# A change to a kernel

A Trainium2 kernel in raw Bass. Each change is traced through the code before it is run; then its result is given, and at the end why.

## The inputs

From the reference program:

~~~python
kernel_name = 'mk_hybrid_d2_jaxref_r8_0ae144'
~~~

The reference program's inputs, by name, type and shape:

~~~text
L0_attn_a_hidden_states: float32 [8, 256, 256]
L0_attn_a_Wq: float32 [2048, 256]
L0_attn_a_Wk: float32 [2048, 256]
L0_attn_a_Wv: float32 [2048, 256]
L0_attn_a_Wg: float32 [2048, 256]
L0_attn_a_Wo: float32 [256, 2048]
L0_attn_a_Ws1: float32 [16, 256]
L0_attn_a_Ws2: float32 [1024, 16]
L0_attn_a_bs2: float32 [1024]
L0_attn_a_g_norm_weight: float32 [128]
L0_attn_b_norm_w: float32 [256]
L0_attn_b_in_proj_w: float32 [3072, 256]
L0_attn_b_in_proj_b: float32 [3072]
L0_attn_b_conv_w: float32 [1536, 1, 4]
L0_attn_b_conv_b: float32 [1536]
L0_attn_b_x_proj_w: float32 [3096, 1536]
L0_attn_b_x_proj_b: float32 [3096]
L0_attn_b_A_log: float32 [24]
L0_attn_b_log2_alpha_base: float32 [24]
L0_attn_b_log2_beta: float32 [24]
L0_attn_b_surprise_ema: float32 [24]
L0_attn_b_out_proj_w: float32 [256, 1536]
L0_attn_b_out_proj_b: float32 [256]
L0_attn_b_res_gate: float32 [1]
L0_ffn_w_gate_up: float32 [2048, 256]
L0_ffn_w_proj: float32 [256, 1024]
L1_attn_a_qkv: float32 [256, 768]
L1_attn_a_o_proj: float32 [256, 256]
L1_attn_a_gamma: float32 [256]
L1_attn_a_beta: float32 [256]
L1_attn_b_w_q: float32 [256, 2048]
L1_attn_b_w_kv: float32 [256, 1024]
L1_attn_b_w_dense: float32 [2048, 256]
L1_ffn_gate_w: float32 [64, 256]
L1_ffn_w1: float32 [64, 176, 256]
L1_ffn_w2: float32 [64, 256, 176]
L1_ffn_w3: float32 [64, 176, 256]
L1_ffn_sw1: float32 [352, 256]
L1_ffn_sw2: float32 [256, 352]
L1_ffn_sw3: float32 [352, 256]
~~~

## The kernel

This version passes the check below. Parts that the changes do not touch are left out, as marked.

~~~python
from contextlib import ExitStack
import concourse.bass as bass
from concourse import mybir
F32 = mybir.dt.float32
BF16 = mybir.dt.bfloat16
F32R = mybir.dt.float32r
U32 = mybir.dt.uint32
I32 = mybir.dt.int32
ALU = mybir.AluOpType
ACT = mybir.ActivationFunctionType
AX = mybir.AxisListType
P = 128
# ... lines 13 to 27 left out
    def wait(self, n):
        self.engine.wait_ge(self.sem, self.base + n)
# ... lines 30 to 43 left out
def pipelined(engine, rounds, step, per_round=None, steps=None):
# ... lines 45 to 75 left out
class SharedParts:
    def __init__(self, sync, gate_up, project, tanh, hidden, add, y_added, rounds, tiles, chunks):
        self.sync, self.gate_up, self.project, self.tanh = sync, gate_up, project, tanh
        self.hidden, self.add, self.y_added = hidden, add, y_added
        self.rounds, self.tiles, self.chunks = rounds, tiles, chunks
# ... lines 81 to 220 left out
def wait(engine, sem, value):
    if not (isinstance(value, int) and value <= 0):
        engine.wait_ge(sem, value)
# ... lines 224 to 297 left out
def attn_a_block(nc, g, a, s, w, wo, ws2, s1, cos, sin, tri, stri):
# ... lines 299 to 308 left out
    qT, kT = ring("qT", 2, [P, 2, SEQ]), ring("kT", 2, [P, 2, SEQ])
# ... lines 310 to 312 left out
    og, sqo = s.sb("og", [P, 2, TPB, DA]), s.sb("sqo", [P, 2, TPB, DA])
    ogT = s.sb("ogT", [P, 2, SEQ])
    nmax, esum, ers = (s.sb(n, [P, TPB, 2]) for n in ("nmax", "esum", "ers"))
    oss, osse, orstd = (s.sb(n, [P, 2, TPB]) for n in ("oss", "oss_eps", "orstd"))
    eps_o = s.sb("eps_o", [P, 2, TPB])
    minus_half = g.minus_half[:, 0:2 * TPB].rearrange("p (u t) -> p u t", u=2)
    Q, K = (s.ps(n, [P, 2, SEQ]) for n in ("Q", "K"))
    VG = s.ps("VG", [P, 2, 2, DA])
    SC = s.ps("SC", [P, 2, 4, P])
    O = s.ps("O", [P, 2, TPB, DA])
    S = s.ps("S", [P, TPB, P])
    Y = s.ps("Y", [P, 512])
    T = Y[:, 0:SEQ]
    (x_high, x_low, w_high, w_low) = (s.sem(n) for n in ("x_high", "x_low", "w_high", "w_low"))
    w_staged = [s.sem(f"w_staged{i}") for i in two]
    slots_out, q_out, k_out, vg_out, sc_out, ok_out, sums_out, esT_out, qvT_out, w2_out, o_out, ogT_out, y_out = (
        s.sem(n) for n in ("slots_out", "q_out", "k_out", "vg_out", "sc_out", "ok_out", "sums_out", "esT_out", "qvT_out",
                           "w2_out", "o_out", "ogT_out", "y_out"))
    clipped, q_roped, k_roped, gs_kept, sc_masked, nmax_ready, enz_ready, qv_ready, w2_masked, og_ready, y_added = (
        s.sem(n) for n in ("clipped", "q_roped", "k_roped", "gs_kept", "sc_masked", "nmax_ready", "enz_ready", "qv_ready",
                           "w2_masked", "og_ready", "y_added"))
    es_ready, vg_kept, esT_kept, ex_ready, qvT_kept, oss_ready, ogT_kept = (
        s.sem(n) for n in ("es_ready", "vg_kept", "esT_kept", "ex_ready", "qvT_kept", "oss_ready", "ogT_kept"))
    eps_set, osse_ready, rstd_ready, dve_steps = (s.sem(n) for n in ("eps_set", "osse_ready", "rstd_ready", "dve_steps"))
    rounds = BATCH * PAIRS
    CHUNKS = PAIR_W // P
    assert CHUNKS == BATCH
    def run(step):
        for n in range(-1, rounds + 2):
            step(n, n + 1 < rounds, 0 <= n < rounds, 0 <= n - 1 < rounds, 0 <= n - 2 < rounds)
    with nc.Block() as block:
        @block.sync
        def _(sp):
            for c in range((PAIRS - 1) * CHUNKS):
                wait(sp, w_low, c - 1)
                at_ = PAIR_W + c * P
                sp.dma_start(stage[c % 2][:], a["w_qkvg"][:, at_:at_ + P].rearrange("(k p) n -> p k n", p=P)).then_inc(w_staged[c % 2], 16)
        @block.tensor
        def _(pe):
            mm, tr = nc.tensor.matmul, nc.tensor.transpose
            PARTS = ((0, 0), (1, 0), (0, 1))
            x = (xh, xl)
            def step(n, front, mid, late, last_):
                m = n + 1
                pr, b = m // BATCH, m % BATCH
                t0 = b * SEQ
                def slots():
                    wait(pe, enz_ready, m)
                    for t in range(TPB):
                        last = mm(S[:, t, :], s1[:, t0 + t * P:t0 + (t + 1) * P], ws2[:, pr * 2 * MA:(pr + 1) * 2 * MA],
                                  start=True, stop=True)
                    last.then_inc(slots_out, 1)
                def project(out, at_, done):
                    for c in two:
                        for k in range(KD):
                            for i, j in PARTS:
                                last = mm(out[:, c, :], w[j][:, pr % 2, k, at_ + c * P:at_ + (c + 1) * P],
                                          x[i][:, k, t0:t0 + SEQ], start=(k + i + j == 0), stop=(k == KD - 1 and j == 1))
                    last.then_inc(done, 1)
                def project_q():
                    if pr == 0:
                        pe.wait_ge(x_low, m + 1)
                    wait(pe, q_roped, m)
                    wait(pe, w_low, pr * CHUNKS)
                    project(Q, 0, q_out)
                def project_k():
                    wait(pe, k_roped, m)
                    project(K, 2 * P, k_out)
                def project_vg(t):
                    wait(pe, vg_kept, 2 * m + t)
                    wait(pe, gs_kept, 2 * m + t)
                    for k in range(KD):
                        for i, j in PARTS:
                            last = mm(VG[:].rearrange("p a u d -> p (a u d)"), x[i][:, k, t0 + t * P:t0 + (t + 1) * P],
                                      w[j][:, pr % 2, k, 4 * P:8 * P], start=(k + i + j == 0), stop=(k == KD - 1 and j == 1))
                    last.then_inc(vg_out, 1)
                def sum_slots():
                    pe.wait_ge(es_ready, m + 1)
                    e = es[m % 2][:].rearrange("p t u m -> p t (u m)")
                    mm(S[:, 0, :], g.upper[:], e[:, 0, :], start=True, stop=True)
# ... lines 393 to 400 stand in the diff
                def scores():
                    pe.wait_ge(q_roped, n + 1)
                    pe.wait_ge(k_roped, n + 1)
                    wait(pe, w2_masked, n - 1)
                    q_, k_ = qT[n % 2], kT[n % 2]
                    for c in two:
                        for u in two:
                            r = slice(u * MA, (u + 1) * MA)
                            mm(SC[:, u, 0:2, :], k_[r, c, 0:P], q_[r, c, :], start=(c == 0), stop=(c == 1), skip_group_check=True)
                    for c in two:
                        for u in two:
                            r = slice(u * MA, (u + 1) * MA)
                            last = mm(SC[:, u, 2, :], k_[r, c, P:SEQ], q_[r, c, P:SEQ], start=(c == 0), stop=(c == 1), skip_group_check=True)
                    last.then_inc(sc_out, 1)
                def by_slots(out, blocks, rhs):
                    mm(out[0], blocks[:, 0, :], rhs[0], start=True, stop=True, skip_group_check=True)
                    mm(out[1], blocks[:, 1, :], rhs[0], start=True, stop=False, skip_group_check=True)
                    return mm(out[1], blocks[:, 2, :], rhs[1], start=False, stop=True, skip_group_check=True)
                def ok():
                    pe.wait_ge(sc_masked, n + 1)
                    for u in two:
                        last = by_slots([SC[:, u, 3, t * MA:(t + 1) * MA] for t in range(TPB)], at[:, u],
                                        [es[n % 2][:, t, u, :] for t in range(TPB)])
                    last.then_inc(ok_out, 1)
# ... lines 425 to 430 stand in the diff
                def weights2():
                    pe.wait_ge(qvT_kept, n)
                    pe.wait_ge(esT_kept, n)
                    if mid:
                        pe.wait_ge(nmax_ready, n + 1)
                    e, q_ = esT[(n - 1) % 3], qvT[(n - 1) % 2]
                    for u in two:
                        r = slice(u * MA, (u + 1) * MA)
                        mm(SC[:, u, 0:2, :], e[r, 0:P], q_[r, :], start=True, stop=True, skip_group_check=True)
                    for u in two:
                        r = slice(u * MA, (u + 1) * MA)
                        last = mm(SC[:, u, 2, :], e[r, P:SEQ], q_[r, P:SEQ], start=True, stop=True, skip_group_check=True)
                    last.then_inc(w2_out, 1)
                def outputs():
                    pe.wait_ge(w2_masked, n)
                    pe.wait_ge(vg_kept, 2 * n)
                    wait(pe, og_ready, n - 1)
                    for u in two:
                        last = by_slots([O[:, u, t, :] for t in range(TPB)], w2[:, u],
                                        [v[(n - 1) % 3][:, t, u, :] for t in range(TPB)])
                    last.then_inc(o_out, 1)
# ... lines 452 to 458 stand in the diff
                            last = tr(Y[:, i * P:(i + 1) * P], og[:, u, t, :], g.ident[:])
                    last.then_inc(ogT_out, 1)
                def project_out():
                    pe.wait_ge(ogT_kept, n - 1)
                    h = ((n - 2) // BATCH) * 2
                    for u in two:
                        for t in range(TPB):
                            last = mm(Y[:, t * D:(t + 1) * D], ogT[:, u, t * P:(t + 1) * P], wo[:, h + u, :],
                                      start=(u + t == 0), stop=(u == 1), skip_group_check=True)
                    last.then_inc(y_out, 1)
                if front:
                    slots()
                    project_q()
# ... lines 472 to 477 stand in the diff
                if mid:
                    ok()
                if front:
                    project_vg(0)
                if last_:
# ... lines 483 to 489 stand in the diff
                    project_vg(1)
                if late:
                    outputs()
                if mid:
                    turn_qv()
            run(step)
        @block.vector
        def _(dve):
            st = Steps(dve, dve_steps)
            V = nc.vector
            def split_x(b):
                at_ = slice(b * SEQ, (b + 1) * SEQ)
                dve.wait_ge(x_high, b + 1)
                V.tensor_tensor(xl[:, :, at_], g.xT[:, :, at_], xh[:, :, at_], ALU.subtract).then_inc(x_low, 1)
            def step(n, front, mid, late, last_):
                m = n + 1
                def clip():
                    dve.wait_ge(slots_out, m + 1)
                    wait(dve, es_ready, m)
                    V.tensor_scalar(sc[:].rearrange("p t u m -> p t (u m)"), S[:], CLAMP, -CLAMP, ALU.min, ALU.max).then_inc(clipped, 1)
                def rope_parts(i, bank, ready):
                    dve.wait_ge(ready, m + 1)
                    st.mark(V.tensor_tensor(turned[i][:], bank[:], cos[:], ALU.mult))
                    st.mark(V.tensor_tensor(crossed[i][:, 0, :], bank[:, 1, :], sin[:, 0, :], ALU.mult))
                    return st.mark(V.tensor_tensor(crossed[i][:, 1, :], bank[:, 0, :], sin[:, 1, :], ALU.mult))
                def rope_sum(i, out, parts, roped):
                    st.wait(parts)
                    wait(dve, sc_out, m - 1)
                    V.tensor_tensor(out[m % 2][:], turned[i][:], crossed[i][:], ALU.add).then_inc(roped, 1)
                def mask_scores():
                    dve.wait_ge(sc_out, n + 1)
                    wait(dve, ok_out, n)
                    V.tensor_tensor(at[:], SC[:, :, 0:3, :], stri[:], ALU.mult).then_inc(sc_masked, 1)
                def ok():
                    dve.wait_ge(ok_out, n + 1)
                    dve.wait_ge(enz_ready, n + 1)
                    wait(dve, ex_ready, n)
                    st.done(V.tensor_tensor(okz[:].rearrange("p t u m -> p u t m"),
                                            SC[:, :, 3, :].rearrange("p u (t m) -> p u t m", t=TPB),
                                            enz[n % 2][:].rearrange("p t u m -> p u t m"), ALU.mult))
                    V.tensor_reduce(nmax[:], okz[:], AX.X, ALU.max, negate=True).then_inc(nmax_ready, 1)
                def enz_():
                    dve.wait_ge(sums_out, m + 1)
                    V.reciprocal(enz[m % 2][:].rearrange("p t u m -> p t (u m)"), S[:]).then_inc(enz_ready, 1)
                def qv_():
                    dve.wait_ge(ex_ready, n + 1)
                    wait(dve, qvT_out, n)
                    st.mark(V.reciprocal(ers[:], esum[:]))
                    st.done(V.tensor_tensor(exz[:], ex[:], enz[n % 2][:], ALU.mult))
                    V.tensor_tensor(qv[:], exz[:], ers[:].unsqueeze(3).to_broadcast([P, TPB, 2, MA]), ALU.mult).then_inc(qv_ready, 1)
                def gate(t):
                    dve.wait_ge(vg_kept, 2 * m + t + 1)
                    V.scalar_tensor_tensor(out=gs[m % 4][:, t], in0=th[t][:], scalar=1.0, in1=VG[:, 1],
                                           op0=ALU.add, op1=ALU.mult).then_inc(gs_kept, 1)
                def mask_w2():
                    dve.wait_ge(w2_out, n)
                    wait(dve, o_out, n - 1)
                    V.tensor_tensor(w2[:], SC[:, :, 0:3, :], tri[:], ALU.mult).then_inc(w2_masked, 1)
                def gate_o():
                    r = n - 2
                    dve.wait_ge(rstd_ready, r + 1)
                    dve.wait_ge(gs_kept, 2 * r + 2)
                    wait(dve, ogT_out, r)
                    for u in two:
                        for t in range(TPB):
                            last = V.scalar_tensor_tensor(out=og[:, u, t, :], in0=O[:, u, t, :], scalar=orstd[:, u, t:t + 1],
                                                          in1=gs[r % 4][:, t, u, :], op0=ALU.mult, op1=ALU.mult)
                    last.then_inc(og_ready, 1)
                def add():
                    b = (n - 2) % BATCH
                    dve.wait_ge(y_out, n - 1)
                    xt = g.x[:, b * TPB:(b + 1) * TPB, :].rearrange("p t d -> p (t d)")
# ... lines 562 to 590 stand in the diff
            split_x(1)
            run(step)
            dve.wait_ge(y_added, rounds)
        @block.scalar
        def _(act):
            F = nc.scalar.activation
            def split_x(b):
                at_ = slice(b * SEQ, (b + 1) * SEQ)
                F(xh[:, :, at_], g.xT[:, :, at_], ACT.Copy).then_inc(x_high, 1)
# ... lines 600 to 606 stand in the diff
                        for t in range(TPB):
                            last = F(sqo[:, u, t, :], O[:, u, t, :], ACT.Square, scale=DA ** -0.5, accum_out=oss[:, u, t:t + 1])
                    last.then_inc(oss_ready, 1)
                def exp_slots():
                    act.wait_ge(clipped, m + 1)
                    wait(act, ok_out, m - 1)
                    F(es[m % 2][:], sc[:], ACT.Exp).then_inc(es_ready, 1)
                def keep_ogT():
                    act.wait_ge(ogT_out, n - 1)
                    wait(act, y_out, n - 2)
                    F(ogT[:].rearrange("p u t -> p (u t)"), Y[:], ACT.Copy).then_inc(ogT_kept, 1)
                def keep_vg(t):
                    act.wait_ge(vg_out, 2 * m + t + 1)
                    wait(act, o_out, m - 2)
                    wait(act, gs_kept, 2 * m + t - 1)
                    F(v[m % 3][:, t], VG[:, 0], ACT.Copy)
                    F(th[t][:], VG[:, 1], ACT.Tanh, scale=0.5).then_inc(vg_kept, 1)
                def softmax():
                    act.wait_ge(nmax_ready, n + 1)
                    wait(act, qv_ready, n)
                    for t in range(TPB):
                        for u in two:
                            last = F(ex[:, t, u, :], okz[:, t, u, :], ACT.Exp, bias=nmax[:, t, u:u + 1], accum_out=esum[:, t, u:u + 1])
                    last.then_inc(ex_ready, 1)
                def keep_esT():
                    act.wait_ge(esT_out, m + 1)
                    wait(act, w2_out, m - 2)
                    F(esT[m % 3][:], T, ACT.Copy).then_inc(esT_kept, 1)
                def keep_qvT():
# ... lines 636 to 645 stand in the diff
                    keep_vg(0)
# ... lines 647 to 655 stand in the diff
                    split_x(m + 2)
            split_x(0)
            split_x(1)
            run(step)
        @block.gpsimd
        def _(pool):
            G = nc.gpsimd
            def split_w(c):
                pr, at_ = c // CHUNKS + 1, (c % CHUNKS) * P
                high, low = (w[i][:, pr % 2, :, at_:at_ + P] for i in two)
                pool.wait_ge(w_staged[c % 2], 16 * (c // 2 + 1))
                wait(pool, vg_out, 2 * BATCH * (pr - 1))
                G.tensor_copy(high, stage[c % 2][:]).then_inc(w_high, 1)
# ... lines 669 to 676 stand in the diff
                    wait(pool, og_ready, r)
                    G.tensor_tensor(orstd[:], osse[:], minus_half, ALU.pow).then_inc(rstd_ready, 1)
                if front and n + 1 < (PAIRS - 1) * CHUNKS:
                    split_w(n + 1)
            G.memset(eps_o[:], EPS_LN).then_inc(eps_set, 1)
            pool.wait_ge(eps_set, 1)
            run(step)
H_FF = 4 * D
GROUP = 64
def ternary_block(nc, g, layer, w_in, groups, rows, wT):
    width = w_in.shape[1]
    W = rows * width
    per = W // GROUP
    KW = width // P
    two = range(2)
    with Scope(nc, layer) as s:
        w32, wb, pos, sign, hat = ([s.sb(f"{n}{i}", [P, W], dt) for i in two] for n, dt in (
            ("w32_", F32), ("wb", BF16), ("magnitude", F32), ("sign", F32), ("hat", F32)))
        mag, scl32, thr = ([s.sb(f"{n}{i}", [P, per]) for i in two] for n in ("mag", "scl32_", "thr"))
        scl = [s.sb(f"scl{i}", [P, per], BF16) for i in two]
        diff, wq = ([s.sb(f"{n}{i}", [P, W], BF16) for i in two] for n in ("diff", "wq"))
        w_out = [s.sb(f"w_out{i}", [P, W]) for i in two]
        ps = [s.ps(f"ps{i}", [P, W]) for i in two]
        loaded, cast, abs_ready, hat_ready, signed, quantised, out_ready, turned, stored = ([s.sem(f"{n}{i}") for i in two] for n in (
            "loaded", "cast", "abs_ready", "hat_ready", "signed", "quantised", "out_ready", "turned", "stored"))
        steps = s.sem("dve_steps")
        def grouped(t):
            return t[:].rearrange("p (a c) -> p a c", c=GROUP)
        def spread(t):
            return t[:].unsqueeze(2).to_broadcast([P, per, GROUP])
        with nc.Block() as block:
            @block.sync
            def _(sp):
                for r in range(groups):
                    i = r % 2
                    wait(sp, cast[i], r // 2)
                    sp.dma_start(w32[i][:].rearrange("p (u n) -> p u n", u=rows),
                                 w_in[r * rows * P:(r + 1) * rows * P, :].rearrange("(u p) n -> p u n", p=P)).then_inc(loaded[i], 16)
            @block.scalar
            def _(act):
                F = nc.scalar.activation
                for r in range(groups + 1):
                    i, c = r % 2, r // 2
                    if r < groups:
                        act.wait_ge(cast[i], c + 1)
                        wait(act, hat_ready[i], c)
                        F(pos[i][:], wb[i][:], ACT.Abs).then_inc(abs_ready[i], 1)
                        wait(act, signed[i], c)
                        F(sign[i][:], wb[i][:], ACT.Sign).then_inc(abs_ready[i], 1)
                    if r >= 1:
                        j, c = (r - 1) % 2, (r - 1) // 2
                        act.wait_ge(quantised[j], c + 1)
                        wait(act, turned[j], c)
                        F(w_out[j][:], wq[j][:], ACT.Copy).then_inc(out_ready[j], 1)
                        act.wait_ge(turned[j], c + 1)
                        F(wT[:, :, (r - 1) * rows * P:r * rows * P].rearrange("p k (u n) -> p u k n", u=rows),
                          ps[j][:].rearrange("p (u k n) -> p u k n", u=rows, k=KW), ACT.Copy).then_inc(stored[j], 1)
                for i in two:
                    wait(act, stored[i], (groups + 1 - i) // 2)
            @block.gpsimd
            def _(pool):
                for r in range(groups):
                    i, c = r % 2, r // 2
                    pool.wait_ge(hat_ready[i], c + 1)
                    pool.wait_ge(abs_ready[i], 2 * c + 2)
                    nc.gpsimd.tensor_tensor(hat[i][:], hat[i][:], sign[i][:], ALU.mult).then_inc(signed[i], 1)
            @block.vector
            def _(dve):
                st = Steps(dve, steps)
                V = nc.vector
                for r in range(groups + 1):
                    i, c = r % 2, r // 2
                    if r < groups:
                        dve.wait_ge(loaded[i], (c + 1) * 16)
                        wait(dve, quantised[i], c)
                        wait(dve, abs_ready[i], 2 * c)
                        V.tensor_copy(wb[i][:], w32[i][:]).then_inc(cast[i], 1)
                    if r >= 1:
                        j, d = (r - 1) % 2, (r - 1) // 2
                        dve.wait_ge(signed[j], d + 1)
# ... lines 757 to 777 left out
def ternary_ffn_block(nc, g, layer, guT, wpT, reloaded=None):
# ... lines 779 to 781 left out
    rounds = TOKENS // NT
    two = range(2)
    with Scope(nc, layer) as s:
# ... lines 785 to 797 left out
        y_added = [s.sem(f"y_added{i}") for i in two]
        with nc.Block() as block:
            @block.tensor
            def _(pe):
# ... lines 802 to 804 left out
                def round_(n, p, back, front):
# ... lines 806 to 822 left out
                    def project(u):
                        pe.wait_ge(low_ready, (n + 1) * CH)
                        wait(pe, y_added[u % 2], n * 2 + u // 2)
# ... lines 826 to 860 left out
            def _(pool):
                def round_(n, p, back, front):
                    m, q = n + 1, 1 - p
                    for j in range(CH):
# ... lines 865 to 871 left out
                        if back and j == 3:
                            pool.wait_ge(ss_copied, n + 1)
                            for i in two:
                                wait(pool, y_added[i], n * 2)
# ... lines 876 to 878 left out
            def _(dve):
# ... lines 880 to 885 left out
                def round_(n, p, back, front):
                    m, q = n + 1, 1 - p
                    for j in range(CH + 1):
# ... lines 889 to 892 left out
                        if back and 4 <= j < 4 + NU:
# ... lines 894 to 897 left out
                            V.scalar_tensor_tensor(out=xt, in0=y[u % 2][:], scalar=inv[:, u:u + 1],
                                                   in1=xt, op0=ALU.mult, op1=ALU.add).then_inc(y_added[u % 2], 1)
# ... lines 900 to 913 left out
                for i in two:
                    dve.wait_ge(y_added[i], TILES // 2)
# ... lines 916 to 1134 left out
def scan_block(nc, g, a, s, xm, surprise, ab, half):
# ... lines 1136 to 1181 left out
    rounds = CM * HB
# ... lines 1183 to 1196 left out
    with nc.Block() as block:
# ... lines 1198 to 1271 left out
        def _(pe):
            mm, tr = nc.tensor.matmul, nc.tensor.transpose
            pe.wait_ge(loaded, 5 * 16)
            def round_(n, p, tail, back, front, split):
# ... lines 1276 to 1306 left out
                def squares():
                    pe.wait_ge(bc_squared, n + 1)
                    pe.wait_ge(xt_kept, n + 1)
                    for h in range(2):
                        for t in range(TPB):
                            c = (h * TPB + t) * 2
                            last = mm(pG[:, 0, c:c + 2], sq[p][:, h, t * P:(t + 1) * P], halfs[:], start=True, stop=True)
                    last.then_inc(ss_out, 1)
# ... lines 1315 to 1357 left out
                if back:
                    squares()
# ... lines 1360 to 1498 left out
def small_attn_block(nc, g, s, wqkv, wo, neg, loaded, made):
# ... lines 1500 to 1516 left out
    (x_copied, q_out, q_kept, k_out, k_kept, v_out, v_kept, s_out, s_masked, max_ready, exp_ready,
     pr_ready, pT_out, pT_kept, c_out, c_kept, y_out, y_added) = (sems(n) for n in (
         "x_copied", "q_out", "q_kept", "k_out", "k_kept", "v_out", "v_kept", "s_out", "s_masked", "max_ready",
         "exp_ready", "pr_ready", "pT_out", "pT_kept", "c_out", "c_kept", "y_out", "y_added"))
    dve_steps, act_steps = s.sem("dve_steps"), s.sem("act_steps")
    rounds = BATCH // 2
    with nc.Block() as block:
# ... lines 1524 to 1533 left out
        def _(pe):
            mm = nc.tensor.matmul
            pe.wait_ge(loaded, 32)
            def round_(r):
                for u in two:
                    for half, (out, kept) in enumerate(((q_out, q_kept), (k_out, k_kept))):
# ... lines 1540 to 1547 left out
                    pe.wait_ge(y_added[u], r)
# ... lines 1549 to 1587 left out
        def _(act):
            st = Steps(act, act_steps)
            F = nc.scalar.activation
            def round_(r):
                st.enter(r, 2)
                for u in two:
                    act.wait_ge(q_out[u], r + 1)
                    F(qkT[u][:, 0:2, :], QK[u][:], ACT.Copy, scale=D ** -0.5).then_inc(q_kept[u], 1)
                    act.wait_ge(k_out[u], r + 1)
# ... lines 1597 to 1616 left out
        def _(dve):
# ... lines 1618 to 1620 left out
            def round_(r):
# ... lines 1622 to 1634 left out
                for u in two:
                    dve.wait_ge(y_out[u], r + 1)
                    xt = g.x[:, ds((r * 2 + u) * TPB, TPB), :]
                    V.tensor_tensor(xt, xt, V_[u][:], ALU.add).then_inc(y_added[u], 1)
# ... lines 1639 to 1642 left out
            for u in two:
                dve.wait_ge(y_added[u], rounds)
# ... lines 1645 to 1671 left out
def route_block(nc, g, a, layer, xn, xn_rows, x_rows, idx, weights):
    U = TILES // 2
    two = range(2)
    with Scope(nc, layer) as s:
# ... lines 1676 to 1695 left out
        with nc.Block() as block:
# ... lines 1697 to 1766 left out
            def _(dve):
# ... lines 1768 to 1844 left out
                dve.wait_ge(shared.y_added, TILES)
def shared_expert(nc, g, a, layer, s):
# ... lines 1847 to 1857 left out
    loaded, silu_ready, gateup_ready, tanh_ready, h_ready, y_ready, y_added = (s.sem(f"shared_{n}") for n in (
        "loaded", "silu_ready", "gateup_ready", "tanh_ready", "h_ready", "y_ready", "y_added"))
    rounds = TILES // UT
# ... lines 1861 to 1874 left out
    def project(pe, c, u):
        n = c * UT + u
        pe.wait_ge(h_ready, (c + 1) * CH)
        wait(pe, y_added, n - 1)
# ... lines 1879 to 1898 left out
    def add(dve, c, u):
        n = c * UT + u
        dve.wait_ge(y_ready, n + 1)
        nc.vector.scalar_tensor_tensor(out=g.x[:, n, :], in0=y[n % 2][:], scalar=0.5, in1=g.x[:, n, :],
                                       op0=ALU.mult, op1=ALU.add).then_inc(y_added, 1)
    return SharedParts(sync=sync, gate_up=gate_up, project=project, tanh=tanh, hidden=hidden, add=add, y_added=y_added,
# ... lines 1905 to 2089 left out
def gqa_block(nc, g, s, wq, wkv, wd, neg, idb, loaded, made):
# ... lines 2091 to 2097 left out
    qT = [[s.sb(f"qT{p}{j}", [P, 2, SEQ]) for j in two] for p in two]
    kT = [s.sb(f"kT{p}", [P, SEQ]) for p in two]
# ... lines 2100 to 2102 left out
    Q = [s.ps(f"Q{j}", [P, 2, SEQ]) for j in two]
# ... lines 2104 to 2110 left out
    q_out, q_kept = ([s.sem(f"{n}{j}") for j in two] for n in ("q_out", "q_kept"))
    k_out, k_kept, v_out, v_kept, y_out, y_added = (s.sem(n) for n in (
        "k_out", "k_kept", "v_out", "v_kept", "y_out", "y_added"))
    dve_steps, act_steps = s.sem("dve_steps"), s.sem("act_steps")
    rounds = BATCH * NG
# ... lines 2116 to 2118 left out
    with nc.Block() as block:
        @block.tensor
        def _(pe):
# ... lines 2122 to 2124 left out
            def round_(n, back, front):
# ... lines 2126 to 2129 left out
                def project_q(j):
# ... lines 2131 to 2133 left out
                    for h in two:
                        at = (2 * j + h) * DG
                        for k in range(KD):
                            for i, w in PARTS:
                                last = mm(Q[j][:, h, :], wqs[w][:, k, gr, at:at + DG], xc[b % 2][i][:, k, :],
                                          start=(k + i + w == 0), stop=(k == KD - 1 and w == 1))
                    last.then_inc(q_out[j], 1)
# ... lines 2141 to 2150 left out
                def project_k():
# ... lines 2152 to 2159 left out
                    last.then_inc(k_out, 1)
                def scores(h):
# ... lines 2162 to 2166 left out
                    qh = qT[p][h // 2]
                    mm(M[h][:, 0, :], idb[:], neg[:], start=True, stop=False)
                    mm(M[h][:, 0, :], qh[:, h % 2, 0:P], kT[p][:, 0:P], start=False, stop=True)
                    mm(M[h][:, 2, :], idb[:], neg[:], start=True, stop=False, skip_group_check=True)
                    mm(M[h][:, 1:3, :], qh[:, h % 2, P:SEQ], kT[p][:], start=False, stop=True,
# ... lines 2172 to 2183 left out
                def dense(h):
                    pe.wait_ge(c_kept[h], n + 1)
                    first = n % NG == 0 and h == 0
                    if first:
                        wait(pe, y_added, n // NG)
# ... lines 2189 to 2225 left out
        def _(act):
# ... lines 2227 to 2232 left out
            def round_(n, back, front):
# ... lines 2234 to 2236 left out
                def keep_q(j):
                    act.wait_ge(q_out[j], m + 1)
                    wait(act, s_out[HPG - 1], m - 1)
                    F(qT[q][j][:], Q[j][:], ACT.Copy, scale=DG ** -0.5).then_inc(q_kept[j], 1)
# ... lines 2241 to 2244 left out
                def keep_k():
                    act.wait_ge(k_out, m + 1)
                    wait(act, s_out[HPG - 1], m - 1)
                    F(kT[q][:], KV[:, 0:SEQ], ACT.Copy).then_inc(k_kept, 1)
# ... lines 2249 to 2283 left out
        def _(dve):
# ... lines 2285 to 2291 left out
            def round_(n, back, front):
# ... lines 2293 to 2313 left out
                if n % NG == NG - 1:
# ... lines 2315 to 2317 left out
                    V.tensor_tensor(xt, xt, Y[:], ALU.add).then_inc(y_added, 1)
            run(round_)
            dve.wait_ge(y_added, BATCH)
        @block.gpsimd
        def _(pool):
            for b in range(BATCH):
                x, to = g.xT[:, :, b * SEQ:(b + 1) * SEQ], xc[b % 2]
                wait(pool, k_out, (b - 1) * NG)
# ... lines 2326 to 2447 left out
~~~

## The check

Each version is built for the chip and then run in the instruction-level simulator with its race detector on. The run must end, and the outputs must be finite and agree with the reference within bounds. A version can fail by a data race, a semaphore race, a deadlock, NaN or inf, wrong values, a read of memory that it has not written, or a refusal by the build. The simulator fills memory that was never written with NaN and refuses most reads of bytes that still belong to an earlier tile. The race detector takes semaphore waits and drains, with what follows from them, as order. Queue order serves between TensorE's matmuls and transposes, except in the row-tile case below; on another engine it does not order a compute instruction's write after an earlier compute instruction's read, whatever the distance. It also counts as data races, when nothing orders them, two engines on one PSUM bank and 32-partition quadrant, reads included; two matmuls from different row tiles of one tiling mode into one bank and quadrant; and two Pool instructions in which different Q7 cores both read or both write the same 16 partitions, the cores being counted from each operand's start partition. A wait on an engine's compute instruction covers its earlier compute instructions. Most reads of SBUF or PSUM bytes last written under another tensor's name are refused, padding included.

## Change 1, to the kernel above

~~~diff
--- before.py
+++ after.py
@@ -393,8 +393,9 @@
                     mm(S[:, 1, :], g.ones[:], e[:, 0, :], start=True, stop=False)
                     mm(S[:, 1, :], g.upper[:], e[:, 1, :], start=False, stop=True).then_inc(sums_out, 1)
                 def turn_es():
+                    pe.wait_ge(es_ready, m + 1)
                     wait(pe, qvT_kept, n)
-                    wait(pe, y_added, n - 1)
+                    wait(pe, y_added, n - 2)
                     for t in range(TPB):
                         last = tr(T[:, t * P:(t + 1) * P], es[m % 2][:, t].rearrange("p u m -> p (u m)"), g.ident[:])
                     last.then_inc(esT_out, 1)
@@ -425,6 +426,7 @@
                 def turn_qv():
                     pe.wait_ge(qv_ready, n + 1)
                     pe.wait_ge(esT_kept, m + 1 if front else n + 1)
+                    wait(pe, y_added, n - 1)
                     for t in range(TPB):
                         last = tr(T[:, t * P:(t + 1) * P], qv[:, t].rearrange("p u m -> p (u m)"), g.ident[:])
                     last.then_inc(qvT_out, 1)
@@ -452,7 +454,10 @@
                 def turn_o():
                     pe.wait_ge(og_ready, n - 1)
                     wait(pe, y_added, n - 2)
-                    pe.wait_ge(qvT_kept, min(n, rounds))
+                    if front:
+                        pe.wait_ge(esT_kept, m + 1)
+                    else:
+                        pe.wait_ge(qvT_kept, min(n, rounds))
                     for u in two:
                         for t in range(TPB):
                             i = u * TPB + t
@@ -472,6 +477,7 @@
                 if mid:
                     scores()
                 if front:
+                    turn_es()
                     project_k()
                 if last_:
                     turn_o()
@@ -483,7 +489,6 @@
                     project_out()
                 if front:
                     sum_slots()
-                    turn_es()
                 if late:
                     weights2()
                 if front:
@@ -562,29 +567,27 @@
                     V.tensor_tensor(xt, xt, Y[:], ALU.add).then_inc(y_added, 1)
                 if front:
                     clip()
-                    q_parts = rope_parts(0, Q, q_out)
+                if last_:
+                    gate_o()
                 if mid:
                     mask_scores()
                 if front:
-                    rope_sum(0, qT, q_parts, q_roped)
-                if last_:
-                    gate_o()
-                if front:
-                    k_parts = rope_parts(1, K, k_out)
+                    rope_sum(0, qT, rope_parts(0, Q, q_out), q_roped)
                 if mid:
                     ok()
                 if front:
-                    rope_sum(1, kT, k_parts, k_roped)
+                    k_parts = rope_parts(1, K, k_out)
                     gate(0)
+                if mid:
+                    qv_()
                 if last_:
                     add()
-                if mid:
-                    qv_()
                 if late:
                     mask_w2()
                 if front:
                     enz_()
                     gate(1)
+                    rope_sum(1, kT, k_parts, k_roped)
                 if front and 0 <= m and m + 2 < BATCH:
                     split_x(m + 2)
             split_x(0)
@@ -600,7 +603,7 @@
             def step(n, front, mid, late, last_):
                 m = n + 1
                 def squares():
-                    r = n - 2
+                    r = n - 1
                     act.wait_ge(o_out, r + 1)
                     wait(act, rstd_ready, r)
                     for u in two:
@@ -636,10 +639,9 @@
                     act.wait_ge(qvT_out, n + 1)
                     wait(act, w2_out, n - 1)
                     F(qvT[n % 2][:], T, ACT.Copy).then_inc(qvT_kept, 1)
-                if last_:
-                    squares()
                 if front:
                     exp_slots()
+                    keep_esT()
                 if last_:
                     keep_ogT()
                 if front:
@@ -647,9 +649,9 @@
                 if mid:
                     softmax()
                 if front:
-                    keep_esT()
-                if front:
                     keep_vg(1)
+                if late:
+                    squares()
                 if mid:
                     keep_qvT()
                 if front and m + 2 < BATCH:
@@ -669,8 +671,8 @@
                 pool.wait_ge(w_high, c + 1)
                 G.tensor_tensor(low, stage[c % 2][:], high, ALU.subtract).then_inc(w_low, 1)
             def step(n, front, mid, late, last_):
-                if last_:
-                    r = n - 2
+                if late:
+                    r = n - 1
                     pool.wait_ge(oss_ready, r + 1)
                     G.tensor_tensor(osse[:], oss[:], eps_o[:], ALU.add).then_inc(osse_ready, 1)
                     pool.wait_ge(osse_ready, r + 1)
~~~

### Trace

1. The diff, in order.
 - PE `turn_es`: adds `es_ready >= m+1`; its `y_added` wait drops from n-1 to n-2 (T, part of the Y bank).
 - PE `turn_qv`: gains `y_added >= n-1`.
 - PE `turn_o`: with `front` waits `esT_kept >= m+1`, else the old `qvT_kept`.
 - PE order: `turn_es` moves from after `sum_slots` to before `project_k`.
 - DVE order: `gate_o` moves up; q parts and sum join after `mask_scores`; the k sum goes last; `qv_` precedes `add`.
 - ACT: `squares` takes r = n-1 under `late`, after `keep_vg(1)`; `keep_esT` follows `exp_slots`.
 - Pool: the statistics take r = n-1 under `late`.

2. The Y bank, PE order in step n: `turn_es`(m), `turn_o`(n-2), `project_out`(n-2), `turn_qv`(n). Can `turn_es` overwrite something unread? The last T content is the qv transpose of round n-1, closed by `wait(pe, qvT_kept, n)`. The last Y sum was that of round n-3, whose add makes `y_added` n-2, exactly the new wait. At n=5 it needs 3 adds, rounds 0 to 2; round 3's Y is not written until later in this step. Closed.

3. Can `turn_o` overwrite esT before ACT copies it? With `front`, `esT_kept >= m+1` is the count that the copy of round m brings, and `turn_es` had already required `qvT_kept >= n`. Without `front`, at n = rounds-1 the last transpose was qv of rounds-2, and min(n, rounds) = rounds-1 covers it; at n = rounds and rounds+1 the value is rounds, all qv copies. Closed.

4. Does `turn_qv` meet an unread Y? It follows `project_out` of round n-2, read by `add`, which increments to n-1. The added wait has that value; at n=0 and n=1 it is at most 0 and skipped, with no output written. DVE `add` and ACT `keep_qvT` therefore never read the Y bank together. `keep_ogT` finishes before `project_out` through `ogT_kept >= n-1`. The bank also holds no open accumulation group across a transpose, as `project_out` starts with `start=(u + t == 0)` and ends before `turn_qv`.

5. The early `turn_es` reads es[m%2]. The added `es_ready >= m+1` covers the write. `exp_slots` next rewrites that slot at round m+2 after `ok_out >= m+1`, which is `ok` of round m, one step later than both `turn_es`(m) and `sum_slots`(m). `keep_esT` writes esT[m%3], last held by round m-3 = n-2; `wait(act, w2_out, m - 2)` is n-1, the count after `weights2` of round n-2. Closed in step n-1, so no loop either.

6. O and the statistics. At n=1 PE `outputs` writes round 0, `o_out` becomes 1; `squares` r=0 waits for 1; Pool waits `oss_ready >= 1` and raises `rstd_ready` to 1; at n=2 `gate_o` r=0 waits for 1. At n=2 `outputs` of round 1 waits `og_ready >= 1`, so O of round 0 has been squared and gated. At general n, `og_ready >= n-1` implies `gate_o`(n-2), which implies `rstd_ready >= n-1`, hence `squares`(n-2). ACT and DVE do not read O at once, because `gate_o`(r) waits for the statistics of r. Last `squares` and Pool round: n = rounds, r = rounds-1. Every round is served once.

7. oss, osse and orstd with r moved: `squares` waits `rstd_ready >= r`, so Pool has read the old oss and osse, and Pool's next write of osse follows `oss_ready`, which follows that. orstd is rewritten after `og_ready >= r`, all of `gate_o`(r-1). For Pool in step n this is n-1, given by DVE's `gate_o`(n-2) early in the same step. Pool's `split_w(n+1)` now sits behind PE step n's `outputs`. Does `project_q` starve? For m = pr*CHUNKS it needs chunks up to m-1 = n, and chunk n is made in Pool step n-1. Closed.

8. Deadlock, first trip n=-1, m=0. PE: slots, project_q, turn_es (es_ready 1), project_k, project_vg(0), sum_slots, project_vg(1). DVE: clip, q rope, k parts, gate(0), enz_, gate(1), k sum, `split_x(2)`. ACT: exp, keep_esT, keep_vg(0), keep_vg(1), `split_x(2)`. PE's `project_vg(1)` needs `gs_kept` 1, and gate(0) needs only `k_out` and `vg_kept` 1, both earlier. It runs through.

9. Middle trip, n=4, m=5. clip follows slots; `gate_o` r=2 needs `rstd_ready` 3 from step 3. `mask_scores` needs scores(4), which needs `k_roped` 5, the last DVE operation of step 3. `turn_es` needs exp; `keep_esT` frees `turn_o`; `keep_ogT` follows. `ok` on PE needs `sc_masked` 5, already ahead in DVE. `project_vg(0)`, `keep_vg(0)`, `softmax` (`nmax_ready` 5, before gate(0)), then `qv_`. `add` needs `y_out` 3, from `project_out`. `mask_w2` needs `weights2`, which needs `nmax_ready`. `outputs` then `squares`, and `turn_qv` needs `qv_ready` and `y_added` 3, both before. `keep_qvT` is after `squares`, which needs no qvT. No cycle.

10. Last trips, n = rounds-1: `turn_qv` takes `esT_kept >= n+1`, already reached. n = rounds: `gate_o`, `add`, `mask_w2`; PE `turn_o`, `project_out`, `weights2`, `outputs`; ACT `keep_ogT`, `squares`. n = rounds+1: `gate_o`, `turn_o`, `keep_ogT`, `project_out`, `add`. All waits have sources.

11. Same-engine reuse on DVE, which queue order does not cover. turned[1] and crossed[1] stay live from the k parts to the end of the step; qv_ uses exz, ers, qv, none of them. The next k parts wait `k_out`, and `project_k` waits `k_roped >= m`, so the old sum has ended, and the K bank reads too. Does the delayed k sum still wait for its own parts? `st.wait(parts)` names their mark; class Steps is left out, but the passing code already put `ok`'s `st.done` between parts and sum. turned[0] follows the same chain through `q_out`. gs[m%4] was last read by `gate_o`(m-4) in step n-1; `turn_o` there waited for it before PE's `project_vg` of m. enz[m%2] was read in step n-1 by qv_, whose `st.done` closed it.

12. Other banks. kT[m%2]: `sc_out >= m-1` is still the wait. VG is rewritten after `vg_kept` and `gs_kept`. SC readers are DVE alone, and the scores, ok, weights2 order and waits stand. S: `sum_slots` follows `es_ready`, hence clip. `turn_es` touches Y only, so its new neighbours, scores in SC and `project_k` in K, share no bank with it. No tensor or size is added.

13. Weighing: no fault found. The riskiest new access is `turn_o`'s overwrite of Y right after the early `turn_es`, closed by `pe.wait_ge(esT_kept, m + 1)`; next is `turn_qv` over Y, closed by `wait(pe, y_added, n - 1)`. The remaining doubt is in left-out helpers. The forecast is a pass.

Verdict before the run: it passes the check (chance of passing: 90 in 100).

### Result

The version passed the check.

## Why change 1 passed

A near version failed with a data race:

~~~text
RaceCondition: Single-core race (core 0)
WRITE(attn_a_es0) without proper synchronization with prior op READ(attn_a_es0) which is PE instruction #55, but this WRITE is only synchronized with PE instructions through #42.
Prior Instruction I-515 :  PE Matmult out=[dt.float32@attn_a_Y_set:[[512, 128], [1, 128]]] in=[dt.float32@all_ident_set:[[128, 128], [1, 128]], dt.float32@attn_a_es0_set:[[256, 128], [1, 128]]] start_tensor_calc=True stop_tensor_calc=True is_transpose=True tile_size=(128, 128) tile_position=(0, 0) 
[cut]
~~~

From that version to this one:

~~~diff
--- before.py
+++ after.py
@@ -394,4 +394,5 @@
                     mm(S[:, 1, :], g.upper[:], e[:, 1, :], start=False, stop=True).then_inc(sums_out, 1)
                 def turn_es():
+                    pe.wait_ge(es_ready, m + 1)
                     wait(pe, qvT_kept, n)
                     wait(pe, y_added, n - 2)
~~~

The easiest place to break is the moved `turn_es()`. Before the change it came after `sum_slots()`, whose `pe.wait_ge(es_ready, m + 1)` also covered the transposes' read of `es[m % 2]`. Now it comes before `project_k()`. Ahead of it in the step, `slots()` waits on `enz_ready` at m and `project_q()` on `q_roped` at m; `scores()` waits on round n and earlier rounds. None of these shows that ACT's `exp_slots()` has written round m. The added `pe.wait_ge(es_ready, m + 1)` does.

The near version differs only by lacking that line. Its message names a WRITE of `attn_a_es0` against a PE transpose that reads `attn_a_es0` into `attn_a_Y`, PE instruction #55, with the write ordered only through #42. The writing instruction is cut from the message. It is likely the `exp_slots()` of the same round: it follows PE only through `slots_out` and `clipped`, while the rewrite two rounds later waits on `ok_out` at m+1, which comes after `turn_es` of round m.

The deciding rule, from the check and the message, is that a read and a write on two engines need semaphore order. The code shows which wait gives it. The Y bank is held by `wait(pe, y_added, n - 2)`, `wait(pe, y_added, n - 1)` in `turn_qv()` and `pe.wait_ge(esT_kept, m + 1)` in `turn_o()`.

The trace in hindsight. The forecast was right. Step 5 decided it: it tied the early read of `es[m%2]` to the added `es_ready >= m+1` and showed the rewrite at round m+2 held by `ok_out >= m+1`. The near run bears out the first half. Steps 2 to 4 close the Y bank, and their counts n-2, n-1 and m+1 recount correctly. One detail of step 9 is false: the k sum is not the last DVE operation of step 3, because `split_x(m + 2)` follows it there. With m = 4, `m + 2 < BATCH` holds, since BATCH equals `PAIR_W // P` and the slice `4 * P:8 * P` makes that at least 8. The step's conclusion stands, because `k_roped` is raised before that operation. Step 13 ranks the `turn_o` overwrite as riskiest; the near run shows that the `es` read also hung on one line. Step 11 rested on the left-out class `Steps` for the delayed k sum and for `enz`; the pass settles those doubts for the checker, with the chip not run.

To carry over. When a block is moved ahead of a neighbour on the same engine, list the waits that the neighbour had been doing for it, and check that each buffer the moved block reads still has a wait on its producer for that round.
